# Two attention-and-expert FFN layers around one retention layer, in chunks

A Trainium2 kernel in raw Bass, and a series of changes to it. Each change is traced through the code, then its result is given.

The kernel walks `NCHUNK` = 8 chunks of 512 tokens and runs `FFN0`, `RET` and `FFN1` on each, with one hand-written instruction stream per engine. The sync queue loads `xin` and stores `xout`. The tensor engine does products and transposes into eight PSUM banks, the scalar engine applies exponentials, Gelu and copies, the vector engine does norms, rotations and routing, and GpSimd does the row-wise scaling and the residual sums of the FFN layers. Most projections use a high and a low float32r part of weights and activations, summed in three matmuls. Order between engines comes from semaphores: a `Signal` turns chunk, layer and step into an absolute threshold, and each consumer waits for the count its producer reaches.

## The inputs

The reference program's inputs, by name, type and shape:

~~~text
L0_attn_x: float32 [16, 256, 128]
L0_attn_Wq: float32 [512, 128]
L0_attn_Wk: float32 [512, 128]
L0_attn_Wv: float32 [1024, 128]
L0_attn_Wg: float32 [1024, 128]
L0_attn_Wo: float32 [128, 1024]
L0_attn_gn_weight: float32 [1024]
L0_attn_gn_bias: float32 [1024]
L0_ffn_positions: int32 [128]
L0_ffn_theta: float32 [32]
L0_ffn_gamma1: float32 [128]
L0_ffn_gamma2: float32 [128]
L0_ffn_q_w: float32 [128, 1024]
L0_ffn_q_b: float32 [1024]
L0_ffn_k_w: float32 [128, 1024]
L0_ffn_k_b: float32 [1024]
L0_ffn_v_w: float32 [128, 1024]
L0_ffn_v_b: float32 [1024]
L0_ffn_o_w: float32 [1024, 128]
L0_ffn_o_b: float32 [128]
L0_ffn_router_w: float32 [128, 31]
L0_ffn_router_b: float32 [31]
L0_ffn_sh_w1: float32 [128, 128]
L0_ffn_sh_b1: float32 [128]
L0_ffn_sh_w2: float32 [128, 128]
L0_ffn_sh_b2: float32 [128]
L0_ffn_re_w1: float32 [31, 128, 128]
L0_ffn_re_b1: float32 [31, 128]
L0_ffn_re_w2: float32 [31, 128, 128]
L0_ffn_re_b2: float32 [31, 128]
~~~

## The kernel

This version passes the check below. Parts that the changes do not touch are left out, as marked.

~~~python
from contextlib import ExitStack
import concourse.bass as bass
import numpy as np
from concourse import mybir
from concourse.alu_op_type import AluOpType as ALU
F32 = mybir.dt.float32
F32R = mybir.dt.float32r
BF16 = mybir.dt.bfloat16
ACT = mybir.ActivationFunctionType
AX_X = mybir.AxisListType.X
P = 128
SEQ = 256
NTOK = 16 * SEQ
CB = 2
T = CB * SEQ
TT = T // P
NCHUNK = NTOK // T
HD = 64
HEADS = 16
HP = HEADS // 2
RHEADS = 8
RHP = RHEADS // 2
FEAT = HEADS * HD
RFEAT = RHEADS * HD
EXPERTS = 31
SLOT = 32
TOPK = 3
AW = 40
EPS = 1e-5
SC = SEQ + P
LAG = 3
NPB = LAG + 1
CALLS = 3
FFN0, RET, FFN1 = range(CALLS)
class Signal:
    def __init__(self, sem, per_layer):
        self.sem, self.per_layer = sem, per_layer
        self.per_chunk = sum(per_layer)
    def at(self, i, layer, n):
        return i * self.per_chunk + (sum(self.per_layer[:layer]) + n)
LOADED = {
    "ow": (P, HP * P), "rwo": (P, RHEADS * P), "shw2": (P, P), "rew2": (P, EXPERTS * P),
    "decay": (P, RHEADS * SEQ), "rcos": (P, SEQ), "rsin": (P, SEQ),
    "identf": (P, P), "g1row": (P, P), "g2row": (P, P), "obrow": (P, P),
    "cols": (P, 100),
}
IN_BF16 = {"identb": (P, P), "maskneg": (P, P), "sel": (3 * SLOT, SLOT)}
SPLIT = {
    "wq": FEAT, "wk": FEAT, "wv": FEAT, "router": P, "shw1": P,
    "rwq": RFEAT, "rwk": RFEAT, "rwv": FEAT, "rwg": FEAT, "rew1": EXPERTS * P,
}
COL = {}
_at = 0
for _n, _w in (("g1", 1), ("g2", 1), ("qb", HP), ("qbs", HP), ("kb", HP), ("kbs", HP), ("vb", HP),
               ("shb1", 1), ("shb2", 1), ("reb1", EXPERTS), ("gnw", RHEADS), ("gnb", RHEADS),
               ("rb", 1), ("theta", 1), ("sign", 1)):
    COL[_n] = (_at, _w)
    _at += _w
COLS = _at
# ... lines 60 to 62 left out
MAGIC = 12582912.0
PI_IN = 3.1415925
def build(nc, x_in, ins, out):
    ctx = ExitStack()
    with ctx:
        def sb(name, shape, dt=F32):
            return ctx.enter_context(nc.sbuf_tensor(name, list(shape), dt))
        def sem(name):
            return ctx.enter_context(nc.semaphore(name))
        def signal(name, ffn=0, ret=0):
            return Signal(sem(name), [ffn, ret, ffn])
        W = {n: sb("c_" + n, s) for n, s in LOADED.items()}
        W.update({n: sb("c_" + n, s, BF16) for n, s in IN_BF16.items()})
        HI = {n: sb("hi_" + n, (P, c), F32R) for n, c in SPLIT.items()}
        LO = {n: sb("lo_" + n, (P, c), F32R) for n, c in SPLIT.items()}
        cosT, sinT = sb("cosT", (P, SEQ)), sb("sinT", (P, SEQ))
        b2p = [sb(f"b2p{j}", (3 * SLOT, P), BF16) for j in range(3)]
        half_neg = sb("half_neg", (P, TT))
        shb2h = sb("shb2h", (P, 1))
        qbh = sb("qbh", (P, 2 * HP))
        def col(name, k=0):
            a = COL[name][0] + k
            return W["cols"][:, a:a + 1]
        xin = sb("xin", (P, TT, P))
        x = sb("x", (P, TT, P))
        actH, actL = sb("actH", (P, T), F32R), sb("actL", (P, T), F32R)
        V = sb("V", (P, TT, FEAT))
        C = sb("C", (P, HP, T))
        G = sb("G", (P, NPB * 2 * SC))
        E_ = sb("E", (P, 8 * T))
        N_ = sb("N", (P, 4 * T))
        pos, b2x = N_[:, 5 * SEQ:6 * SEQ], N_[0:3 * SLOT, 6 * SEQ:6 * SEQ + P]
        PT = sb("PT", (P, 2, 2, SC))
        stat = sb("stat", (P, TT, 6))
# ... lines 97 to 107 left out
        lmx, lsum, linv = sb("lmx", (P, TT)), sb("lsum", (P, TT)), sb("linv", (P, TT))
        g3 = sb("g3", (P, TT, 3 * SLOT), BF16)
        gT = sb("gT", (3 * SLOT, T), BF16)
        prob = G[:, :].rearrange("p (u h s) -> p u h s", u=NPB, h=2)
        sg = G[:, 0:6 * T].rearrange("p (u h s) -> p u h s", u=3, h=2)
        qT = [E_[:, k * T:(k + 1) * T] for k in (0, 1)]
        kT = [E_[:, k * T:(k + 1) * T] for k in (2, 3)]
        rc = [E_[:, k * T:(k + 1) * T] for k in (4, 5)]
        rsw = [E_[:, k * T:(k + 1) * T] for k in (6, 7)]
        hsb = [E_[:, k * T:(k + 1) * T] for k in (0, 1, 2)]
        hg = [E_[:, k * T:(k + 1) * T] for k in (3, 4)]
        yT = E_[:, 5 * T:6 * T]
        lgT = E_[0:SLOT, 6 * T:7 * T]
        small = E_[:, 7 * T:8 * T]
        lg = small[:, 0:TT * EXPERTS].rearrange("p (t e) -> p t e", t=TT)
        ex = small[:, P:P + TT * EXPERTS].rearrange("p (t e) -> p t e", t=TT)
# ... lines 124 to 126 left out
        xnb, ao, res, z = tiles(0), tiles(1), tiles(2), tiles(3)
        xout = tiles(1)
        onrm = [N_[:, k * T:(k + 1) * T].rearrange("p (h q v) -> p h q v", h=2, q=2) for k in (0, 1)]
        og_in = [N_[:, k * T:(k + 1) * T].rearrange("p (h s) -> p h s", h=2) for k in (2, 3)]
        BK = [ctx.enter_context(nc.psum_tensor(f"bank{j}", [P, 512], F32)) for j in range(2)]
        SP2 = ctx.enter_context(nc.psum_tensor("scores", [P, 4, 512], F32))
        BL = [ctx.enter_context(nc.psum_tensor(f"bank{j}", [P, 512], F32)) for j in (6, 7)]
        proj_ps, ctx_ps = BK
        S = [SP2[:, 0:2, :], SP2[:, 2:4, :]]
        four = [SP2[:, j, :] for j in range(4)]
        pt_ps = BL
        s_w = {n: sem("s_ld_" + n) for n in ("const", "attn", "expert", "ret")}
        s_stage = [sem(f"s_stage{j}") for j in range(3)]
        s_hi = sem("s_hi")
        s_lo = sem("s_lo")
        s_prep = sem("s_prep")
        s_angle = sem("s_angle")
        s_sin = sem("s_sin")
        s_ready = sem("s_ready")
        s_pool0 = sem("s_pool0")
        s_taken, s_taken_pe, s_taken_pool = sem("s_taken"), sem("s_taken_pe"), sem("s_taken_pool")
        s_xin = sem("s_xin")
        s_out = sem("s_out")
        n_stat = Signal(sem("n_stat"), [2 * TT, 2 * TT, 2 * TT])
        n_var = Signal(sem("n_var"), [2, 1, 2])
        n_rs = Signal(sem("n_rs"), [2, 1, 2])
        n_z = Signal(sem("n_z"), [2 * TT, TT, 2 * TT])
        n_zT = Signal(sem("n_zT"), [2, 1, 2])
        n_hi = Signal(sem("n_hi"), [2, 1, 2])
        n_lo = Signal(sem("n_lo"), [2, 1, 2])
        x_new = Signal(sem("x_new"), [1, 1, 1])
        xn_step = signal("xn_step", 1)
        xn_ready = signal("xn_ready", 1)
        ao_ready = signal("ao_ready", 1)
        ss_ready = signal("ss_ready", 1)
        res_step = signal("res_step", 3)
        res_ready = signal("res_ready", 1)
        v_acc, v_out = signal("v_acc", 8, 8), signal("v_out", 8, 8)
        qk_acc = signal("qk_acc", 2 * HP, 2 * RHP)
# ... lines 166 to 186 left out
        ro_acc = signal("ro_acc", 0, 2 * RHP)
        ro_stat = signal("ro_stat", 0, 16 * RHP)
        ro_var, ro_rs = signal("ro_var", 0, 2 * RHP), signal("ro_rs", 0, 2 * RHP)
        on_out = signal("on_out", 0, 2 * RHP)
        ot_acc, ot_out = signal("ot_acc", 0, 2 * RHP), signal("ot_out", 0, 2 * RHP)
        gp_acc, gp_out = signal("gp_acc", 0, RHEADS), signal("gp_out", 0, RHEADS)
        og_out = signal("og_out", 0, 2 * RHP)
        reduced = [N_[:, 0:SEQ], N_[:, SEQ:2 * SEQ]]
        ang, turn, part = N_[:, 2 * SEQ:3 * SEQ], N_[:, 3 * SEQ:4 * SEQ], N_[:, 4 * SEQ:5 * SEQ]
        mask_in, sel_in = E_[:, 0:P], E_[0:3 * SLOT, P:P + SLOT]
        room = [V[:, :, :].rearrange("p t f -> p (t f)"), C[:, :, :].rearrange("p h t -> p (h t)")]
        x_v = x_in.rearrange("(c t p) d -> c p t d", t=TT, p=P)
        out_v = out.rearrange("(c t p) d -> c p t d", t=TT, p=P)
        block = ctx.enter_context(nc.Block())
        place = {"wq": (0, 0), "wk": (0, FEAT), "wv": (0, 2 * FEAT), "router": (0, 3 * FEAT),
                 "shw1": (0, 3 * FEAT + P), "rwq": (1, 0), "rwk": (1, RFEAT), "rwv": (1, 2 * RFEAT),
                 "rwg": (1, 2 * RFEAT + FEAT), "rew1": (0, 0)}
        order = list(SPLIT)
        raw = {n: room[r][:, o:o + SPLIT[n]] for n, (r, o) in place.items()}
        N_CONST = len(LOADED) + 4
        @block.sync
        def _(sp):
            for n in order[:3]:
                sp.dma_start(raw[n], ins[n]).then_inc(s_stage[0], 16)
            sp.dma_start(W["cols"][:, :], ins["cols"]).then_inc(s_w["const"], 16)
            sp.dma_start(pos, ins["pos"]).then_inc(s_w["const"], 16)
            sp.dma_start(b2x, ins["b2x"]).then_inc(s_w["const"], 16)
            sp.dma_start(mask_in, ins["maskneg"]).then_inc(s_w["const"], 16)
            sp.dma_start(sel_in, ins["sel"]).then_inc(s_w["const"], 16)
            for n in ("identf", "g1row", "g2row", "obrow", "rcos", "rsin",
                      "ow", "shw2"):
                sp.dma_start(W[n][:, :], ins[n]).then_inc(s_w["const"], 16)
            for n in order[3:9]:
                sp.dma_start(raw[n], ins[n]).then_inc(s_stage[1], 16)
            for n in ("decay", "rwo", "rew2"):
                sp.dma_start(W[n][:, :], ins[n]).then_inc(s_w["const"], 16)
            sp.wait_ge(s_lo, 5)
            sp.dma_start(raw["rew1"], ins["rew1"]).then_inc(s_stage[2], 16)
            sp.sem_inc(s_out, 16)
            sp.dma_start(xin[:, :, :], x_v[0]).then_inc(s_xin, 16)
            with sp.Fori(0, NCHUNK - 1) as i:
                sp.wait_ge(res_ready.sem, res_ready.at(i, FFN0, 1))
                sp.dma_start(xin[:, :, :], x_v[i + 1]).then_inc(s_xin, 16)
                sp.wait_ge(x_new.sem, x_new.at(i, FFN1, 1))
                sp.dma_start(out_v[i], xout).then_inc(s_out, 16)
            sp.wait_ge(x_new.sem, x_new.at(NCHUNK - 1, FFN1, 1))
            sp.dma_start(out_v[NCHUNK - 1], xout).then_inc(s_out, 16)
            sp.wait_ge(s_out, 16 * (NCHUNK + 1))
        @block.gpsimd
        def _(pool):
            pool.memset(half_neg[:, :], -0.5).then_inc(s_pool0, 1)
            pool.memset(g3[:, :, :], 0.0).then_inc(s_pool0, 1)
            pool.memset(aff[:, :, :], -1.0).then_inc(s_pool0, 1)
            pool.wait_ge(s_w["const"], 16 * N_CONST)
            pool.wait_ge(s_pool0, 3)
            def row(name):
                r = W[name]
                return r[:, :].unsqueeze(1).broadcast_to((P, TT, P))
            def rsqrt(i, layer, n):
                pool.wait_ge(n_var.sem, n_var.at(i, layer, n + 1))
                pool.tensor_tensor(rs[:, :], wv_[:, :], half_neg[:, :], ALU.pow).then_inc(n_rs.sem, 1)
# ... lines 248 to 254 left out
            def ffn(i, layer, src):
                rsqrt(i, layer, 0)
                pool.wait_ge(n_z.sem, n_z.at(i, layer, TT))
                pool.tensor_tensor(xnb, z, row("g1row"), ALU.mult).then_inc(xn_step.sem, 1)
                pool.wait_ge(xn_step.sem, xn_step.at(i, layer, 1))
                pool.tensor_tensor(xnb, xnb, row("obrow"), ALU.add).then_inc(xn_ready.sem, 1)
                rotated(i, layer, 0, HP)
                rotated(i, layer, 1, HP)
                for u in range(2 * HP + 1):
                    if u + 2 < 2 * HP:
                        rotated(i, layer, u + 2, HP)
                    if u >= 1:
                        n = u - 1
                        pool.wait_ge(p_inv.sem, p_inv.at(i, layer, n + 1))
                        pool.sem_inc(s_taken_pool, 1)
                        for h in range(2):
                            for q, (a, b) in enumerate(((0, P), (P, SC))):
                                w = prob[:, n % NPB, h, a:b]
                                last = pool.tensor_scalar(w, w, rinv[:, n % NPB, q, h:h + 1], 1.0, ALU.mult, ALU.mult)
                        last.then_inc(p_norm.sem, 1)
                rsqrt(i, layer, 1)
                pool.wait_ge(n_z.sem, n_z.at(i, layer, 2 * TT))
                pool.tensor_tensor(res, z, row("g2row"), ALU.mult).then_inc(res_step.sem, 1)
                pool.wait_ge(res_step.sem, res_step.at(i, layer, 1))
                pool.tensor_tensor(res, res, ao, ALU.add).then_inc(res_step.sem, 1)
                pool.wait_ge(res_step.sem, res_step.at(i, layer, 2))
                pool.sem_inc(s_taken_pool, 1)
                pool.tensor_scalar(res, res, 0.5, 1.0, ALU.mult, ALU.mult).then_inc(res_step.sem, 1)
                pool.wait_ge(res_step.sem, res_step.at(i, layer, 3))
                pool.tensor_tensor(res, res, src[:, :, :], ALU.add).then_inc(res_ready.sem, 1)
            def retention(i):
                rsqrt(i, RET, 0)
                rotated(i, RET, 0, RHP)
                rotated(i, RET, 1, RHP)
                for u in range(2 * RHP + 3):
                    if u + 2 < 2 * RHP:
                        rotated(i, RET, u + 2, RHP)
                    if 1 <= u <= 2 * RHP:
                        n = u - 1
                        pool.wait_ge(ro_var.sem, ro_var.at(i, RET, n + 1))
                        pool.tensor_tensor(rrs[:, n % 2, :], rw_[:, n % 2, :], half_neg[:, :], ALU.pow)\
                            .then_inc(ro_rs.sem, 1)
                    if u >= 3:
                        n = u - 3
                        hp, b = n // 2, n % 2
                        pool.wait_ge(ot_out.sem, ot_out.at(i, RET, n + 1))
                        pool.wait_ge(gp_out.sem, gp_out.at(i, RET, 2 * hp + 2))
                        for h in range(2):
                            last = pool.tensor_tensor(C[:, 2 * hp + h, b * SEQ:(b + 1) * SEQ], og_in[n % 2][:, h, :],
                                                      sg[:, hp % 3, h, b * SEQ:(b + 1) * SEQ], ALU.mult)
                        last.then_inc(og_out.sem, 1)
            with pool.Fori(0, NCHUNK) as i:
                ffn(i, FFN0, xin)
                retention(i)
                ffn(i, FFN1, x)
        @block.scalar
        def _(act):
            act.wait_ge(s_w["const"], 16 * N_CONST)
            for k, n in enumerate(order):
                act.wait_ge(s_stage[0 if k < 3 else 1 if k < 9 else 2], 16 * (3 if k < 3 else 6 if k < 9 else 1))
# ... lines 315 to 319 left out
            def values(i, layer):
                for j in range(2 * TT):
                    act.wait_ge(v_acc.sem, v_acc.at(i, layer, j + 1))
                    act.activation(V[:, j // 2, (j % 2) * 512:(j % 2 + 1) * 512], four[j % 4], ACT.Copy)\
                        .then_inc(v_out.sem, 1)
            def ffn(i, layer):
                act.wait_ge(n_zT.sem, n_zT.at(i, layer, 1))
                act.activation(actH[:, :], ctx_ps[:, :], ACT.Copy, scale=col("g1")).then_inc(n_hi.sem, 1)
                values(i, layer)
                for u in range(2 * HP + LAG):
                    n = u - LAG
                    if n >= 0:
                        act.wait_ge(pt1.sem, pt1.at(i, layer, n + 1))
                        act.activation(PT[:, n % 2, 1, :], pt_ps[1][:, 0:SC], ACT.Copy).then_inc(pt1_out.sem, 1)
                    if u < 2 * HP:
                        act.wait_ge(mx.sem, mx.at(i, layer, u + 1))
                        for h in range(2):
                            for q, (a, b) in enumerate(((0, P), (P, SC))):
                                last = act.activation(prob[:, u % NPB, h, a:b], S[u % 2][:, h, a:b], ACT.Exp,
                                                      bias=negm[:, u % 2, q, h:h + 1],
                                                      accum_out=rsum[:, u % NPB, q, h:h + 1])
                        last.then_inc(p_exp.sem, 1)
                    if n >= 0:
                        act.wait_ge(c_acc.sem, c_acc.at(i, layer, n + 1))
                        act.activation(C[:, n // 2, (n % 2) * SEQ:(n % 2 + 1) * SEQ], ctx_ps[:, 0:SEQ], ACT.Identity,
                                       bias=col("vb", n // 2)).then_inc(c_out.sem, 1)
                act.wait_ge(ao_ready.sem, ao_ready.at(i, layer, 1))
                for t in range(TT):
                    last = act.activation(z[:, t, :], ao[:, t, :], ACT.Square, accum_out=wv_[:, t:t + 1])
                last.then_inc(ss_ready.sem, 1)
                act.wait_ge(n_zT.sem, n_zT.at(i, layer, 2))
                act.activation(actH[:, :], ctx_ps[:, :], ACT.Copy, scale=col("g2")).then_inc(n_hi.sem, 1)
                act.wait_ge(lg_acc.sem, lg_acc.at(i, layer, 1))
                act.activation(lgT, proj_ps[0:SLOT, :], ACT.Identity, bias=W["cols"][0:SLOT, COL["rb"][0]:COL["rb"][0] + 1])\
                    .then_inc(lg_out.sem, 1)
                act.wait_ge(lg_sub.sem, lg_sub.at(i, layer, 1))
                act.activation(ex, lg, ACT.Exp).then_inc(lg_exp.sem, 1)
                for k in range(EXPERTS + 1):
                    act.wait_ge(h_acc.sem, h_acc.at(i, layer, k + 1))
                    if k >= 4:
                        act.wait_ge(hg_out.sem, hg_out.at(i, layer, k - 3))
                    act.activation(hsb[k % 3], four[k % 2], ACT.Gelu,
                                   bias=col("shb1") if k == 0 else col("reb1", k - 1)).then_inc(h_out.sem, 1)
                act.wait_ge(y_acc.sem, y_acc.at(i, layer, 1))
                act.activation(yT, pt_ps[0][:, :], ACT.Identity, bias=shb2h[:, 0:1], scale=0.5).then_inc(y_out.sem, 1)
            def retention(i):
                act.wait_ge(n_zT.sem, n_zT.at(i, RET, 1))
                act.activation(actH[:, :], ctx_ps[:, :], ACT.Copy).then_inc(n_hi.sem, 1)
                values(i, RET)
                def silu(c):
                    act.wait_ge(gp_acc.sem, gp_acc.at(i, RET, c + 1))
                    if c >= 6:
                        act.wait_ge(og_out.sem, og_out.at(i, RET, 2 * (c // 2 - 2)))
                    act.activation(sg[:, (c // 2) % 3, c % 2, :], proj_ps[:, :], ACT.Silu).then_inc(gp_out.sem, 1)
                silu(0)
                silu(1)
                for u in range(2 * RHP + 3):
                    if u >= 3:
                        n = u - 3
                        act.wait_ge(ot_acc.sem, ot_acc.at(i, RET, n + 1))
                        if n >= 2:
                            act.wait_ge(og_out.sem, og_out.at(i, RET, n - 1))
                        for h in range(2):
                            c = 2 * (n // 2) + h
                            last = act.activation(og_in[n % 2][:, h, :], ctx_ps[:, h * SEQ:(h + 1) * SEQ], ACT.Identity,
                                                  bias=col("gnb", c), scale=col("gnw", c))
                        last.then_inc(ot_out.sem, 1)
                    if u % 2 == 1 and u // 2 + 1 < RHP:
                        silu(u + 1)
                        silu(u + 2)
# ... lines 390 to 394 left out
        def _(pe):
            pe.wait_ge(s_w["const"], 16 * N_CONST)
            pe.wait_ge(s_lo, len(order))
            pe.wait_ge(s_ready, 1)
            def product(dst, wn, a, b, tok=None):
                for k, (w, y) in enumerate(((HI, actH), (LO, actH), (HI, actL))):
                    w = w[wn][:, a:b]
                    y = y[:, :] if tok is None else y[:, tok * P:(tok + 1) * P]
                    last = pe.matmul(dst, w if tok is None else y, y if tok is None else w, start=k == 0, stop=k == 2)
                return last
# ... lines 405 to 411 left out
            def values(i, layer, wn):
                for j in range(2 * TT):
                    if j >= 4:
                        pe.wait_ge(v_out.sem, v_out.at(i, layer, j - 3))
                    product(four[j % 4], wn, (j % 2) * 512, (j % 2 + 1) * 512, tok=j // 2).then_inc(v_acc.sem, 1)
            def project(i, layer, j, wq, wk):
                if j >= 1:
                    pe.wait_ge(qk_read.sem, qk_read.at(i, layer, j))
                hp = j // 2
                product(proj_ps[:, :], (wq, wk)[j % 2], hp * P, (hp + 1) * P).then_inc(qk_acc.sem, 1)
# ... lines 422 to 427 left out
            def ffn(i, layer):
# ... lines 429 to 433 left out
                for u in range(2 * HP + LAG):
# ... lines 435 to 446 left out
                    if u < 2 * HP:
# ... lines 448 to 451 left out
                        for h in range(2):
# ... lines 453 to 455 left out
                            pe.matmul(dst[:, 0:P], q[:, 0:P], k[:, 0:P], start=True, stop=False)
                            pe.matmul(dst[:, 0:P], W["identb"][:, :], W["maskneg"][:, :], start=False, stop=True)
                            pe.matmul(dst[:, P:SC], q[:, P:SEQ], k, start=True, stop=False)
                            last = pe.matmul(dst[:, 2 * P:SC], W["identb"][:, :], W["maskneg"][:, :], start=False, stop=True)
                        last.then_inc(s_acc.sem, 1)
                    if n >= 0:
# ... lines 462 to 473 left out
                pe.wait_ge(c_out.sem, c_out.at(i, layer, 2 * HP))
                output(i, layer, W["ow"])
                transposed(i, layer, 1)
                product(proj_ps[:, :], "router", 0, P).then_inc(lg_acc.sem, 1)
                def expert_in(k):
                    if k >= 2:
                        pe.wait_ge(h_out.sem, h_out.at(i, layer, k - 1))
                    if k == 0:
                        last = product(four[0], "shw1", 0, P)
                    else:
                        last = product(four[k % 2], "rew1", (k - 1) * P, k * P)
                    last.then_inc(h_acc.sem, 1)
                def spread(k):
                    if k >= 3:
                        pe.wait_ge(hg_out.sem, hg_out.at(i, layer, k - 2))
                    pe.matmul(four[2 + k % 2], W["sel"][:, k - 1:k].broadcast_to((3 * SLOT, P)), gT[:, :],
                              start=True, stop=True).then_inc(gb_acc.sem, 1)
                def expert_out(k):
                    if k == 0:
                        pe.wait_ge(h_out.sem, h_out.at(i, layer, 1))
                        pe.matmul(pt_ps[0][:, :], W["shw2"][:, :], hsb[0], start=True, stop=False)
                    else:
                        pe.wait_ge(hg_out.sem, hg_out.at(i, layer, k))
                        pe.matmul(pt_ps[0][:, :], W["rew2"][:, (k - 1) * P:k * P], hg[k % 2], start=False, stop=False)
                expert_in(0)
                expert_in(1)
                pe.wait_ge(lg_out.sem, lg_out.at(i, layer, 1))
                pe.sem_inc(s_taken_pe, 1)
                for t in range(TT):
                    last = pe.transpose(ctx_ps[:, t * SLOT:(t + 1) * SLOT], lgT[:, t * P:(t + 1) * P],
                                        W["identf"][0:SLOT, 0:SLOT])
                last.then_inc(lg_tm.sem, 1)
                expert_out(0)
                pe.wait_ge(g_ready.sem, g_ready.at(i, layer, 1))
                for t in range(TT):
                    last = pe.transpose(pt_ps[1].bitcast(BF16)[0:3 * SLOT, t * P:(t + 1) * P], g3[:, t, :], W["identb"][:, :])
                last.then_inc(gT_acc.sem, 1)
                pe.wait_ge(gT_out.sem, gT_out.at(i, layer, 1))
# ... lines 512 to 521 left out
                for t in range(TT):
                    last = pe.transpose(pt_ps[1][:, t * P:(t + 1) * P], yT[:, t * P:(t + 1) * P], W["identf"][:, :])
                last.then_inc(yt_acc.sem, 1)
            def retention(i):
# ... lines 526 to 586 left out
                output(i, RET, W["rwo"])
            with pe.Fori(0, NCHUNK) as i:
                ffn(i, FFN0)
                retention(i)
                ffn(i, FFN1)
        @block.vector
        def _(dve):
            count = [0]
            def link(ins):
                count[0] += 1
                ins.then_inc(s_prep, 1)
                dve.wait_ge(s_prep, count[0])
            dve.wait_ge(s_w["const"], 16 * N_CONST)
            link(dve.tensor_scalar(ang, pos, col("theta"), None, ALU.mult))
            for j, shift in ((0, 0.25), (1, 0.0)):
                link(dve.tensor_scalar(turn, ang, float(np.float32(1 / (2 * np.pi))), shift, ALU.mult, ALU.add))
                link(dve.tensor_scalar(part, turn, MAGIC, None, ALU.add))
                link(dve.tensor_scalar(turn, part, -MAGIC, None, ALU.add))
                src = ang
                for c in (TWO_PI_1, TWO_PI_2, TWO_PI_3):
                    link(dve.scalar_tensor_tensor(out=part, in0=turn, scalar=-c, in1=src, op0=ALU.mult, op1=ALU.add))
                    src = part
                if shift:
                    link(dve.tensor_scalar(part, part, float(np.float32(np.pi / 2)), None, ALU.add))
                link(dve.tensor_scalar(reduced[j], part, PI_IN, -PI_IN, ALU.min, ALU.max))
                dve.sem_inc(s_angle, 1)
            for k, n in enumerate(order):
                dve.wait_ge(s_hi, k + 1)
                dve.scalar_tensor_tensor(out=LO[n][:, :], in0=raw[n], scalar=HD ** -0.5 if n == "wq" else 1.0,
                                         in1=HI[n][:, :].bitcast(F32), op0=ALU.mult, op1=ALU.subtract).then_inc(s_lo, 1)
            for n, v in (("identb", W["identf"][:, :]), ("maskneg", mask_in), ("sel", sel_in)):
                link(dve.tensor_copy(W[n][:, :], v))
            dve.wait_ge(s_sin, 2)
            link(dve.tensor_scalar(sinT[:, :], sinT[:, :], col("sign"), None, ALU.mult))
            link(dve.tensor_scalar(shb2h[:, :], col("shb2"), 0.5, None, ALU.mult))
            a = COL["qb"][0]
            link(dve.tensor_scalar(qbh[:, :], W["cols"][:, a:a + 2 * HP], HD ** -0.5, None, ALU.mult))
            b2 = b2x
            for j in range(3):
                link(dve.tensor_copy(b2p[j][:, :], b2))
                if j < 2:
                    link(dve.tensor_tensor(b2, b2, b2p[j][:, :], ALU.subtract))
            dve.wait_ge(s_pool0, 3)
            dve.sem_inc(s_ready, 1)
            swap = [p ^ 1 for p in range(32)]
            def table(tb):
                return tb[:, :].unsqueeze(1).broadcast_to((P, CB, SEQ))
            def by_batch(ap):
                return ap.rearrange("p (b s) -> p b s", b=CB)
            def apart():
                dve.sem_inc(s_taken, 1)
            def layer_norm(i, layer, src, ffn):
                for t in range(TT):
                    dve.bn_stats(stat[:, t, :], src[:, t, :]).then_inc(n_stat.sem, 1)
                dve.wait_ge(n_stat.sem, n_stat.at(i, layer, TT))
                apart()
                for t in range(TT):
                    dve.bn_aggr(mv[:, t, :], stat[:, t, :]).then_inc(n_stat.sem, 1)
                dve.wait_ge(n_stat.sem, n_stat.at(i, layer, 2 * TT))
                mul, add = (1.0 + EPS, EPS * EPS) if ffn else (1.0, EPS)
                dve.tensor_scalar(wv_[:, :], mv[:, :, 1], mul, add, ALU.mult, ALU.add).then_inc(n_var.sem, 1)
                dve.wait_ge(n_rs.sem, n_rs.at(i, layer, 1))
                for t in range(TT):
                    dve.tensor_scalar(z[:, t, :], src[:, t, :], mv[:, t, 0:1], rs[:, t:t + 1],
                                      ALU.subtract, ALU.mult).then_inc(n_z.sem, 1)
            def low_part(i, layer, n, gamma):
                dve.wait_ge(n_hi.sem, n_hi.at(i, layer, n + 1))
                dve.scalar_tensor_tensor(out=actL[:, :], in0=ctx_ps[:, :], scalar=gamma, in1=actH[:, :].bitcast(F32),
                                         op0=ALU.mult, op1=ALU.subtract).then_inc(n_lo.sem, 1)
# ... lines 656 to 673 left out
            def ffn(i, layer, src, dst):
                if layer == FFN0:
                    dve.wait_ge(s_xin, i * 16 + 16)
                layer_norm(i, layer, src, True)
                low_part(i, layer, 0, col("g1"))
# ... lines 679 to 689 left out
                        dve.tensor_reduce(negm[:, u % 2, 0, :], S[u % 2][:, :, 0:P], AX_X, ALU.max, negate=True)
                        dve.tensor_reduce(negm[:, u % 2, 1, :], S[u % 2][:, :, P:SC], AX_X, ALU.max, negate=True)\
                            .then_inc(mx.sem, 1)
                    if 1 <= u <= 2 * HP:
                        dve.wait_ge(p_exp.sem, p_exp.at(i, layer, u))
                        dve.reciprocal(rinv[:, (u - 1) % NPB, :, :], rsum[:, (u - 1) % NPB, :, :]).then_inc(p_inv.sem, 1)
                dve.wait_ge(o_acc.sem, o_acc.at(i, layer, 1))
                dve.wait_ge(xn_ready.sem, xn_ready.at(i, layer, 1))
                if layer == FFN0:
                    dve.wait_ge(s_out, i * 16 + 16)
                dve.tensor_tensor(ao, pt_ps[0][:, :].rearrange("p (t d) -> p t d", t=TT), xnb, ALU.add)\
                    .then_inc(ao_ready.sem, 1)
                dve.wait_ge(ss_ready.sem, ss_ready.at(i, layer, 1))
                dve.tensor_scalar(wv_[:, :], wv_[:, :], 1.0 / P, EPS, ALU.mult, ALU.add).then_inc(n_var.sem, 1)
                dve.wait_ge(n_rs.sem, n_rs.at(i, layer, 2))
                for t in range(TT):
                    dve.tensor_scalar(z[:, t, :], ao[:, t, :], rs[:, t:t + 1], None, ALU.mult).then_inc(n_z.sem, 1)
                low_part(i, layer, 1, col("g2"))
                steps = [0]
                def step(ins):
                    steps[0] += 1
                    ins.then_inc(rt_step.sem, 1)
                    dve.wait_ge(rt_step.sem, rt_step.at(i, layer, steps[0]))
                def note(ins):
                    steps[0] += 1
                    ins.then_inc(rt_step.sem, 1)
                def wide(ap):
                    return ap[:, :].unsqueeze(2).broadcast_to((P, TT, EXPERTS))
                dve.wait_ge(lg_tm.sem, lg_tm.at(i, layer, 1))
                logits = ctx_ps[:, 0:TT * SLOT].rearrange("p (t e) -> p t e", t=TT)[:, :, 0:EXPERTS]
                step(dve.tensor_reduce(lmx[:, :], logits, AX_X, ALU.max, negate=True))
                dve.tensor_tensor(lg, logits, wide(lmx), ALU.add).then_inc(lg_sub.sem, 1)
                dve.wait_ge(lg_exp.sem, lg_exp.at(i, layer, 1))
                step(dve.tensor_reduce(lsum[:, :], ex, AX_X, ALU.add))
                step(dve.reciprocal(linv[:, :], lsum[:, :]))
                step(dve.tensor_tensor(aff[:, :, 0:EXPERTS], ex, wide(linv), ALU.mult))
                apart()
                for t in range(TT):
                    note(dve.max(top[:, t, :], aff[:, t, :]))
                dve.wait_ge(rt_step.sem, rt_step.at(i, layer, steps[0]))
                step(dve.memset(top[:, :, TOPK:8], -1.0))
                apart()
                for t in range(TT):
                    note(dve.match_replace(rest[:, t, :], top[:, t, :], aff[:, t, :], 0.0))
                dve.wait_ge(rt_step.sem, rt_step.at(i, layer, steps[0]))
                step(dve.tensor_tensor(gate[:, :, 0:EXPERTS], aff[:, :, 0:EXPERTS], rest[:, :, 0:EXPERTS], ALU.subtract))
                part_ = [g3[:, :, j * SLOT:j * SLOT + EXPERTS] for j in range(3)]
                g_, r_ = gate[:, :, 0:EXPERTS], gres[:, :, 0:EXPERTS]
                step(dve.tensor_copy(part_[0], g_))
                step(dve.tensor_tensor(r_, g_, part_[0], ALU.subtract))
                step(dve.tensor_copy(part_[1], r_))
                dve.tensor_tensor(part_[2], r_, part_[1], ALU.subtract).then_inc(g_ready.sem, 1)
                assert steps[0] == rt_step.per_layer[layer], steps[0]
                dve.wait_ge(gT_acc.sem, gT_acc.at(i, layer, 1))
                dve.tensor_copy(gT[:, :], pt_ps[1].bitcast(BF16)[0:3 * SLOT, 0:T]).then_inc(gT_out.sem, 1)
                for k in range(1, EXPERTS + 1):
                    dve.wait_ge(gb_acc.sem, gb_acc.at(i, layer, k))
                    dve.wait_ge(h_out.sem, h_out.at(i, layer, k + 1))
                    dve.tensor_tensor(hg[k % 2], hsb[k % 3], four[2 + k % 2], ALU.mult).then_inc(hg_out.sem, 1)
                dve.wait_ge(yt_acc.sem, yt_acc.at(i, layer, 1))
                dve.wait_ge(res_ready.sem, res_ready.at(i, layer, 1))
                dve.tensor_tensor(dst, pt_ps[1][:, :].rearrange("p (t d) -> p t d", t=TT), res, ALU.add)\
                    .then_inc(x_new.sem, 1)
                dve.wait_ge(x_new.sem, x_new.at(i, layer, 1))
            def retention(i):
                layer_norm(i, RET, x, False)
                low_part(i, RET, 0, 1.0)
                rotate(i, RET, 0)
                rotate(i, RET, 1)
                for u in range(2 * RHP + 3):
                    if u % 2 == 0 and u + 3 < 2 * RHP:
                        rotate(i, RET, u + 2)
                        rotate(i, RET, u + 3)
                    if u < 2 * RHP:
                        hp = u // 2
                        dve.wait_ge(s_acc.sem, s_acc.at(i, RET, u + 1))
                        dec = W["decay"][:, :].rearrange("p (h s) -> p h s", h=RHEADS)[:, 2 * hp:2 * hp + 2, :]
                        dve.tensor_tensor(PT[:, u % 2, :, 0:SEQ], S[u % 2][:, :, 0:SEQ], dec, ALU.mult)
                        dve.tensor_tensor(PT[:, u % 2, :, SEQ:SC], S[u % 2][:, :, SEQ:SC], dec[:, :, 0:P], ALU.mult)\
                            .then_inc(a_out.sem, 1)
                    if 2 <= u <= 2 * RHP + 1:
                        n = u - 2
                        dve.wait_ge(ro_rs.sem, ro_rs.at(i, RET, n + 1))
                        for hq in range(4):
                            last = dve.tensor_scalar(onrm[n % 2][:, hq // 2, hq % 2, :], pt_ps[n % 2][:, hq * P:(hq + 1) * P],
                                                     rmv[:, n % 2, hq, 0:1], rrs[:, n % 2, hq:hq + 1], ALU.subtract, ALU.mult)
                        last.then_inc(on_out.sem, 1)
                    if 1 <= u <= 2 * RHP:
                        n = u - 1
                        dve.wait_ge(ro_acc.sem, ro_acc.at(i, RET, n + 1))
                        for hq in range(4):
                            dve.bn_stats(rstat[:, n % 2, hq, :], pt_ps[n % 2][:, hq * P:(hq + 1) * P]).then_inc(ro_stat.sem, 1)
                        dve.wait_ge(ro_stat.sem, ro_stat.at(i, RET, 8 * n + 4))
                        apart()
                        for hq in range(4):
                            dve.bn_aggr(rmv[:, n % 2, hq, :], rstat[:, n % 2, hq, :]).then_inc(ro_stat.sem, 1)
                        dve.wait_ge(ro_stat.sem, ro_stat.at(i, RET, 8 * n + 8))
                        dve.tensor_scalar(rw_[:, n % 2, :], rmv[:, n % 2, :, 1], 1.0, EPS, ALU.mult, ALU.add)\
                            .then_inc(ro_var.sem, 1)
                dve.wait_ge(o_acc.sem, o_acc.at(i, RET, 1))
                dve.tensor_tensor(x[:, :, :], pt_ps[0][:, :].rearrange("p (t d) -> p t d", t=TT), x[:, :, :], ALU.add)\
                    .then_inc(x_new.sem, 1)
                dve.wait_ge(x_new.sem, x_new.at(i, RET, 1))
            with dve.Fori(0, NCHUNK) as i:
                ffn(i, FFN0, xin, x[:, :, :])
                retention(i)
                ffn(i, FFN1, x, xout)
def shape_constants():
    f = np.float32
    c = {"identf": np.eye(P, dtype=f), }
    rows = np.arange(P)
    c["maskneg"] = np.where(rows[None, :] > rows[:, None], -1e30, 0.0).astype(f)
    sel = np.zeros((3 * SLOT, SLOT), f)
    for j in range(3):
        sel[j * SLOT + np.arange(EXPERTS), np.arange(EXPERTS)] = 1
    c["sel"] = sel
    c["pos"] = np.broadcast_to(np.arange(SEQ, dtype=f), (P, SEQ)).copy()
    gamma = f(1) - np.exp2(f(-5) - np.arange(RHEADS, dtype=f))
    s = np.log2(gamma).astype(f)
    rel = (np.arange(SEQ, dtype=f)[None, :] - rows[:, None].astype(f))
    d = np.where(rel[:, None, :] >= 0, np.exp2(rel[:, None, :] * s[None, :, None]), f(0)) * f(HD ** -0.5)
    c["decay"] = d.astype(f).reshape(P, RHEADS * SEQ)
    inv = (f(1) / np.power(f(10000), np.arange(0, HD, 2, dtype=f) / f(HD))).astype(f)
    ang = (np.arange(SEQ, dtype=f)[None, :] * inv[:, None]).astype(f)
    sign = np.where(rows % 2 == 0, -1, 1).astype(f)
    pair = (rows % HD) // 2
    c["rcos"] = np.cos(ang)[pair].astype(f)
    c["rsin"] = (np.sin(ang)[pair] * sign[:, None]).astype(f)
    return c, sign
def kernel(**inputs):
    import concourse.bacc as bacc
    from concourse.bass_utils import run_bass_kernel_spmd
    a = {k.replace("L0_ffn_", "f_").replace("L0_attn_", "r_"): np.asarray(v) for k, v in inputs.items()}
    arrays, sign = shape_constants()
    pairs = lambda v: v.reshape(-1, P).T
    by_pair = lambda w: w.reshape(-1, P, P).transpose(1, 0, 2).reshape(P, -1)
    swap = np.arange(P) ^ 1
    arrays["wq"], arrays["wk"], arrays["wv"] = a["f_q_w"], a["f_k_w"], a["f_v_w"]
    router = np.zeros((P, P), np.float32)
    router[:, :EXPERTS] = a["f_router_w"]
    arrays["router"] = router
    arrays["shw1"], arrays["shw2"] = a["f_sh_w1"], a["f_sh_w2"]
    arrays["rew1"] = a["f_re_w1"].transpose(1, 0, 2).reshape(P, -1)
    arrays["rew2"] = a["f_re_w2"].transpose(1, 0, 2).reshape(P, -1)
    arrays["ow"] = by_pair(a["f_o_w"])
    mix = np.arange(RFEAT).reshape(RHEADS, 2, HD // 2).transpose(0, 2, 1).reshape(-1)
    arrays["rwq"], arrays["rwk"] = a["r_Wq"][mix].T, a["r_Wk"][mix].T
    arrays["rwv"], arrays["rwg"] = a["r_Wv"].T, a["r_Wg"].T
    arrays["rwo"] = by_pair(a["r_Wo"].T)
    for name, key in (("g1row", "f_gamma1"), ("g2row", "f_gamma2"), ("obrow", "f_o_b")):
        arrays[name] = np.broadcast_to(a[key][None, :], (P, P))
    b2x = np.zeros((3, SLOT, P), np.float32)
    b2x[:, :EXPERTS] = a["f_re_b2"][None]
    arrays["b2x"] = b2x.reshape(3 * SLOT, P)
    rb = np.zeros((P, 1), np.float32)
    rb[:EXPERTS, 0] = a["f_router_b"]
    vec = {"g1": a["f_gamma1"][:, None], "g2": a["f_gamma2"][:, None],
           "qb": pairs(a["f_q_b"]), "qbs": pairs(a["f_q_b"])[swap], "kb": pairs(a["f_k_b"]),
           "kbs": pairs(a["f_k_b"])[swap], "vb": pairs(a["f_v_b"]), "shb1": a["f_sh_b1"][:, None],
           "shb2": a["f_sh_b2"][:, None], "reb1": a["f_re_b1"].T, "gnw": pairs(a["r_gn_weight"]),
           "gnb": pairs(a["r_gn_bias"]), "rb": rb, "theta": a["f_theta"][(np.arange(P) % HD) // 2][:, None],
# ... lines 851 to 858 left out
    for n, v in arrays.items():
        v = np.ascontiguousarray(v)
        feeds["in_" + n] = v
        ins[n] = nc.dram_tensor("in_" + n, v.shape, mybir.dt.from_np(v.dtype), kind="ExternalInput").ap()
    out = nc.dram_tensor("out_x", (NTOK, P), F32, kind="ExternalOutput").ap()
# ... lines 864 to 867 left out
~~~

## The check

Each version is built for the chip and then run in the instruction-level simulator with its race detector on. The run must end, and the outputs must be finite and agree with the reference within bounds. A version can fail by a data race (a PSUM bank conflict among them), a semaphore race, a deadlock, NaN or inf, wrong values, a read of memory that it has not written, or a refusal by the build. The simulator fills memory that was never written with NaN and refuses most reads of bytes that still belong to an earlier tile.

## Change 1, to the kernel above

~~~diff
--- before.py
+++ after.py
@@ -44,7 +44,7 @@
     "identf": (P, P), "g1row": (P, P), "g2row": (P, P), "obrow": (P, P),
     "cols": (P, 100),
 }
-IN_BF16 = {"identb": (P, P), "maskneg": (P, P), "sel": (3 * SLOT, SLOT)}
+LOADED_BF = {"identb": (P, P), "maskneg": (P, P), "sel": (3 * SLOT, SLOT)}
 SPLIT = {
     "wq": FEAT, "wk": FEAT, "wv": FEAT, "router": P, "shw1": P,
     "rwq": RFEAT, "rwk": RFEAT, "rwv": FEAT, "rwg": FEAT, "rew1": EXPERTS * P,
@@ -72,7 +72,7 @@
         def signal(name, ffn=0, ret=0):
             return Signal(sem(name), [ffn, ret, ffn])
         W = {n: sb("c_" + n, s) for n, s in LOADED.items()}
-        W.update({n: sb("c_" + n, s, BF16) for n, s in IN_BF16.items()})
+        W.update({n: sb("c_" + n, s, BF16) for n, s in LOADED_BF.items()})
         HI = {n: sb("hi_" + n, (P, c), F32R) for n, c in SPLIT.items()}
         LO = {n: sb("lo_" + n, (P, c), F32R) for n, c in SPLIT.items()}
         cosT, sinT = sb("cosT", (P, SEQ)), sb("sinT", (P, SEQ))
@@ -193,7 +193,6 @@
         og_out = signal("og_out", 0, 2 * RHP)
         reduced = [N_[:, 0:SEQ], N_[:, SEQ:2 * SEQ]]
         ang, turn, part = N_[:, 2 * SEQ:3 * SEQ], N_[:, 3 * SEQ:4 * SEQ], N_[:, 4 * SEQ:5 * SEQ]
-        mask_in, sel_in = E_[:, 0:P], E_[0:3 * SLOT, P:P + SLOT]
         room = [V[:, :, :].rearrange("p t f -> p (t f)"), C[:, :, :].rearrange("p h t -> p (h t)")]
         x_v = x_in.rearrange("(c t p) d -> c p t d", t=TT, p=P)
         out_v = out.rearrange("(c t p) d -> c p t d", t=TT, p=P)
@@ -203,7 +202,7 @@
                  "rwg": (1, 2 * RFEAT + FEAT), "rew1": (0, 0)}
         order = list(SPLIT)
         raw = {n: room[r][:, o:o + SPLIT[n]] for n, (r, o) in place.items()}
-        N_CONST = len(LOADED) + 4
+        N_CONST = len(LOADED) + len(LOADED_BF) + 2
         @block.sync
         def _(sp):
             for n in order[:3]:
@@ -211,10 +210,8 @@
             sp.dma_start(W["cols"][:, :], ins["cols"]).then_inc(s_w["const"], 16)
             sp.dma_start(pos, ins["pos"]).then_inc(s_w["const"], 16)
             sp.dma_start(b2x, ins["b2x"]).then_inc(s_w["const"], 16)
-            sp.dma_start(mask_in, ins["maskneg"]).then_inc(s_w["const"], 16)
-            sp.dma_start(sel_in, ins["sel"]).then_inc(s_w["const"], 16)
             for n in ("identf", "g1row", "g2row", "obrow", "rcos", "rsin",
-                      "ow", "shw2"):
+                      "identb", "maskneg", "sel", "ow", "shw2"):
                 sp.dma_start(W[n][:, :], ins[n]).then_inc(s_w["const"], 16)
             for n in order[3:9]:
                 sp.dma_start(raw[n], ins[n]).then_inc(s_stage[1], 16)
@@ -614,8 +611,6 @@
                 dve.wait_ge(s_hi, k + 1)
                 dve.scalar_tensor_tensor(out=LO[n][:, :], in0=raw[n], scalar=HD ** -0.5 if n == "wq" else 1.0,
                                          in1=HI[n][:, :].bitcast(F32), op0=ALU.mult, op1=ALU.subtract).then_inc(s_lo, 1)
-            for n, v in (("identb", W["identf"][:, :]), ("maskneg", mask_in), ("sel", sel_in)):
-                link(dve.tensor_copy(W[n][:, :], v))
             dve.wait_ge(s_sin, 2)
             link(dve.tensor_scalar(sinT[:, :], sinT[:, :], col("sign"), None, ALU.mult))
             link(dve.tensor_scalar(shb2h[:, :], col("shb2"), 0.5, None, ALU.mult))
@@ -795,11 +790,12 @@
                 retention(i)
                 ffn(i, FFN1, x, xout)
 def shape_constants():
+    import ml_dtypes
     f = np.float32
-    c = {"identf": np.eye(P, dtype=f), }
+    c = {"identf": np.eye(P, dtype=f), "identb": np.eye(P, dtype=ml_dtypes.bfloat16)}
     rows = np.arange(P)
-    c["maskneg"] = np.where(rows[None, :] > rows[:, None], -1e30, 0.0).astype(f)
-    sel = np.zeros((3 * SLOT, SLOT), f)
+    c["maskneg"] = np.where(rows[None, :] > rows[:, None], -1e30, 0.0).astype(ml_dtypes.bfloat16)
+    sel = np.zeros((3 * SLOT, SLOT), ml_dtypes.bfloat16)
     for j in range(3):
         sel[j * SLOT + np.arange(EXPERTS), np.arange(EXPERTS)] = 1
     c["sel"] = sel
~~~

The change has the host supply `identb`, `maskneg` and `sel` as bfloat16 and loads them directly into `W`, dropping the staging views and the vector copies. Two things are to be checked: whether `N_CONST` equals the number of loads that increment `s_w["const"]`, and whether each of the three arrays reaches its `W` tile with matching dtype, shape and values.

`LOADED` has 12 entries and `LOADED_BF` has 3, so `N_CONST = len(LOADED) + len(LOADED_BF) + 2` is 17. On the sync queue `cols`, `pos` and `b2x` are three loads, the tuple from `identf` to `shw2` now holds eleven, and `decay`, `rwo`, `rew2` are three more. That is 17 loads of 16, or 272. The four engines wait for `16 * N_CONST` = 272, a count that needs every one of them.

`shape_constants` now builds the three arrays in `ml_dtypes.bfloat16`, and the DRAM tensor takes `mybir.dt.from_np(v.dtype)`. Both ends are bfloat16, so the sync queue is asked for no cast, which the Trainium skill's "DMA: Bandwidth & Descriptors" allows only from GpSimd. Shapes are 128×128, 128×128 and 96×32 on both sides.

Zeros and ones are exact in bfloat16, and -1e30 is now rounded to bfloat16 on the host, where the removed copy rounded its fp32 value; either way it stays a huge negative mask. `link` raises `count[0]` per instruction given to it, so dropping three copies keeps increments and waits equal.

Verdict: it passes the check.

Result: the version passed the check.

## Change 2, on top of change 1

~~~diff
--- before.py
+++ after.py
@@ -144,7 +144,6 @@
         s_sin = sem("s_sin")
         s_ready = sem("s_ready")
         s_pool0 = sem("s_pool0")
-        s_taken, s_taken_pe, s_taken_pool = sem("s_taken"), sem("s_taken_pe"), sem("s_taken_pool")
         s_xin = sem("s_xin")
         s_out = sem("s_out")
         n_stat = Signal(sem("n_stat"), [2 * TT, 2 * TT, 2 * TT])
@@ -196,6 +195,7 @@
         room = [V[:, :, :].rearrange("p t f -> p (t f)"), C[:, :, :].rearrange("p h t -> p (h t)")]
         x_v = x_in.rearrange("(c t p) d -> c p t d", t=TT, p=P)
         out_v = out.rearrange("(c t p) d -> c p t d", t=TT, p=P)
+        xg = xin[:, :, :]
         block = ctx.enter_context(nc.Block())
         place = {"wq": (0, 0), "wk": (0, FEAT), "wv": (0, 2 * FEAT), "router": (0, 3 * FEAT),
                  "shw1": (0, 3 * FEAT + P), "rwq": (1, 0), "rwk": (1, RFEAT), "rwv": (1, 2 * RFEAT),
@@ -219,16 +219,12 @@
                 sp.dma_start(W[n][:, :], ins[n]).then_inc(s_w["const"], 16)
             sp.wait_ge(s_lo, 5)
             sp.dma_start(raw["rew1"], ins["rew1"]).then_inc(s_stage[2], 16)
-            sp.sem_inc(s_out, 16)
-            sp.dma_start(xin[:, :, :], x_v[0]).then_inc(s_xin, 16)
-            with sp.Fori(0, NCHUNK - 1) as i:
-                sp.wait_ge(res_ready.sem, res_ready.at(i, FFN0, 1))
-                sp.dma_start(xin[:, :, :], x_v[i + 1]).then_inc(s_xin, 16)
+            with sp.Fori(0, NCHUNK) as i:
+                sp.wait_ge(res_ready.sem, i * res_ready.per_chunk)
+                sp.dma_start(xg, x_v[i]).then_inc(s_xin, 16)
                 sp.wait_ge(x_new.sem, x_new.at(i, FFN1, 1))
                 sp.dma_start(out_v[i], xout).then_inc(s_out, 16)
-            sp.wait_ge(x_new.sem, x_new.at(NCHUNK - 1, FFN1, 1))
-            sp.dma_start(out_v[NCHUNK - 1], xout).then_inc(s_out, 16)
-            sp.wait_ge(s_out, 16 * (NCHUNK + 1))
+            sp.wait_ge(s_out, 16 * NCHUNK)
         @block.gpsimd
         def _(pool):
             pool.memset(half_neg[:, :], -0.5).then_inc(s_pool0, 1)
@@ -263,7 +259,6 @@
                     if u >= 1:
                         n = u - 1
                         pool.wait_ge(p_inv.sem, p_inv.at(i, layer, n + 1))
-                        pool.sem_inc(s_taken_pool, 1)
                         for h in range(2):
                             for q, (a, b) in enumerate(((0, P), (P, SC))):
                                 w = prob[:, n % NPB, h, a:b]
@@ -275,7 +270,6 @@
                 pool.wait_ge(res_step.sem, res_step.at(i, layer, 1))
                 pool.tensor_tensor(res, res, ao, ALU.add).then_inc(res_step.sem, 1)
                 pool.wait_ge(res_step.sem, res_step.at(i, layer, 2))
-                pool.sem_inc(s_taken_pool, 1)
                 pool.tensor_scalar(res, res, 0.5, 1.0, ALU.mult, ALU.mult).then_inc(res_step.sem, 1)
                 pool.wait_ge(res_step.sem, res_step.at(i, layer, 3))
                 pool.tensor_tensor(res, res, src[:, :, :], ALU.add).then_inc(res_ready.sem, 1)
@@ -495,7 +489,7 @@
                 expert_in(0)
                 expert_in(1)
                 pe.wait_ge(lg_out.sem, lg_out.at(i, layer, 1))
-                pe.sem_inc(s_taken_pe, 1)
+                pe.wait_ge(s_ready, 1)
                 for t in range(TT):
                     last = pe.transpose(ctx_ps[:, t * SLOT:(t + 1) * SLOT], lgT[:, t * P:(t + 1) * P],
                                         W["identf"][0:SLOT, 0:SLOT])
@@ -629,7 +623,7 @@
             def by_batch(ap):
                 return ap.rearrange("p (b s) -> p b s", b=CB)
             def apart():
-                dve.sem_inc(s_taken, 1)
+                dve.wait_ge(s_pool0, 3)
             def layer_norm(i, layer, src, ffn):
                 for t in range(TT):
                     dve.bn_stats(stat[:, t, :], src[:, t, :]).then_inc(n_stat.sem, 1)
@@ -691,7 +685,7 @@
                 dve.wait_ge(o_acc.sem, o_acc.at(i, layer, 1))
                 dve.wait_ge(xn_ready.sem, xn_ready.at(i, layer, 1))
                 if layer == FFN0:
-                    dve.wait_ge(s_out, i * 16 + 16)
+                    dve.wait_ge(s_out, i * 16)
                 dve.tensor_tensor(ao, pt_ps[0][:, :].rearrange("p (t d) -> p t d", t=TT), xnb, ALU.add)\
                     .then_inc(ao_ready.sem, 1)
                 dve.wait_ge(ss_ready.sem, ss_ready.at(i, layer, 1))
~~~

The change folds the first load and last store into one sync loop, rebases `s_out`, and removes the `s_taken` semaphores, putting already-satisfied-style waits at some sites. Two things are to be checked: whether the `res_ready` and `s_out` thresholds protect `xin` and `xout` from early overwriting, and whether every dependency around the former increments is ordered by a wait that can be met.

`res_ready` counts 1, 0, 1 over the layers, so `i * res_ready.per_chunk` is 2i. For `i` = 0 it passes at once. Later, both residual sums of chunk i-1 are done, and the sync queue has also passed `x_new.at(i, FFN1, 1)` for that chunk. `xin` is read only in `FFN0`, by `layer_norm` and by the add ending in `res_ready`, so load i meets no reader.

`ao` and `xout` are both `tiles(1)`. Before writing `ao` in `FFN0` the vector engine waits for `i * 16` on `s_out`. Store i follows this chunk's last `x_new`, so the count can come only from stores 0 to i-1, all landed. The last wait, `16 * NCHUNK`, covers all eight.

`apart()` waits for the three memset increments of `s_pool0`, and the tensor engine for the one of `s_ready`. Both engines passed these thresholds before their loops. The removed increments held nothing back; the order lies in the neighbouring waits, `n_stat`, `ro_stat`, `rt_step`, `p_inv`, `res_step` and `lg_out`, all kept.

Verdict: it passes the check.

Result: the version passed the check.

## Change 3, on top of change 1

~~~diff
--- before.py
+++ after.py
@@ -193,6 +193,7 @@
         og_out = signal("og_out", 0, 2 * RHP)
         reduced = [N_[:, 0:SEQ], N_[:, SEQ:2 * SEQ]]
         ang, turn, part = N_[:, 2 * SEQ:3 * SEQ], N_[:, 3 * SEQ:4 * SEQ], N_[:, 4 * SEQ:5 * SEQ]
+        mask_in, sel_in = E_[:, 0:P], E_[0:3 * SLOT, P:P + SLOT]
         room = [V[:, :, :].rearrange("p t f -> p (t f)"), C[:, :, :].rearrange("p h t -> p (h t)")]
         x_v = x_in.rearrange("(c t p) d -> c p t d", t=TT, p=P)
         out_v = out.rearrange("(c t p) d -> c p t d", t=TT, p=P)
@@ -202,7 +203,7 @@
                  "rwg": (1, 2 * RFEAT + FEAT), "rew1": (0, 0)}
         order = list(SPLIT)
         raw = {n: room[r][:, o:o + SPLIT[n]] for n, (r, o) in place.items()}
-        N_CONST = len(LOADED) + len(LOADED_BF) + 2
+        N_CONST = len(LOADED) + 4
         @block.sync
         def _(sp):
             for n in order[:3]:
~~~

The change defines the views `mask_in` and `sel_in` over `E_` again and sets `N_CONST` to `len(LOADED) + 4`. Two things are to be checked: whether the views in `E_` leave every other use of that buffer undisturbed, and whether a wait for `16 * N_CONST` on `s_w["const"]` implies that every constant load has landed.

`mask_in` and `sel_in` slice `E_`: columns 0 to 127, and columns 128 to 159 on 96 partitions. A slice is an access pattern and issues no instruction. The diff adds no load into them and no copy out of them, so `qT` and the other tenants of `E_` keep their bytes.

`LOADED` has 12 entries, so `N_CONST` is now 16 and the wait is for 256. The version it starts from issues `cols`, `pos` and `b2x`, eleven loads from the tuple with `identb`, `maskneg` and `sel`, then `decay`, `rwo` and `rew2`. That is 17 loads, 272 in all, and the queue places no wait among them.

The Trainium skill's "DMA: Bandwidth & Descriptors" says completion is not first-in first-out per issuing engine. So the detector can count 256 as reached by the first sixteen loads with `rew2` outstanding, or by the last sixteen with `cols` outstanding. `act.wait_ge(s_w["const"], 16 * N_CONST)` may pass after either, a semaphore race. On a chip too, the scalar engine could go on before `rew2` has landed.

Verdict: it fails with a semaphore race.

Result: the version failed with a semaphore race.

~~~text
SemaphoreRace: Activation (I-723) waits for semaphore $100 s_ld_const >= 256, which can be met by SP (I-55) (incremented it to 16), SP (I-56) (incremented it to 32), SP (I-57) (incremented it to 48), SP (I-58) (incremented it to 64), SP (I-59) (incremented it to 80), SP (I-60) (incremented it to 96), SP (I-61) (incremented it to 112), SP (I-62) (incremented it to 128), SP (I-63) (incremented it to 144), SP (I-64) (incremented it to 160), SP (I-65) (incremented it to 176), SP (I-66) (incremented it to 192), SP (I-67) (incremented it to 208), SP (I-68) (incremented it to 224), SP (I-75) (incremented it to 240), SP (I-76) (incremented it to 256) and also by SP (I-56) (incremented it to 32), SP (I-57) (incremented it to 48), SP (I-58) (incremented it to 64), SP (I-59) (incremented it to 80), SP (I-60) (incremented it to 96), SP (I-61) (incremented it to 112), SP (I-62) (incremented it to 128), SP (I-63) (incremented it to 144), SP (I-64) (incremented it to 160), SP (I-65) (incremented it to 176), SP (I-66) (incremented it to 192), SP (I-67) (incremented it to 208), SP (I-68) (incremented it to 224), SP (I-75) (incremented it to 240), SP (I-76) (incremented it to 256), SP (I-77) (incremented it to 272): on hardware the wait may pass after either.
~~~
